# A change to a kernel

A Trainium2 kernel in raw Bass. Each change is traced through the code before it is run; then its result is given, and at the end why.

## The inputs

From the reference program:

~~~python
kernel_name = 'mk_recurrent_d4_jaxref_r8_427dd6'
~~~

The reference program's inputs, by name, type and shape:

~~~text
L0_attn_x: float32 [32, 256, 128]
L0_attn_Wq: float32 [128, 128]
L0_attn_bq: float32 [128]
L0_attn_Wk: float32 [128, 128]
L0_attn_bk: float32 [128]
L0_attn_Wv: float32 [128, 128]
L0_attn_bv: float32 [128]
L0_attn_Wbeta: float32 [128, 16]
L0_attn_bbeta: float32 [16]
L0_attn_Wo: float32 [128, 128]
L0_attn_bo: float32 [128]
L0_ffn_fast_b: float32 [16, 16]
L0_ffn_w_fc: float32 [512, 128]
L0_ffn_w_proj: float32 [128, 512]
L0_ffn_u: float32 [512, 16]
L0_ffn_v: float32 [16, 128]
L0_ffn_gate: float32 []
L1_attn_w_in: float32 [128, 128]
L1_attn_w_out: float32 [128, 128]
L1_attn_w_gate: float32 [128, 128]
L1_attn_b_gate: float32 [128]
L1_attn_log_decay: float32 [64]
L1_attn_frequency: float32 [64]
L1_attn_coupling: float32 [4, 16, 16]
L1_attn_w_mlp1: float32 [512, 128]
L1_attn_b_mlp1: float32 [512]
L1_attn_w_mlp2: float32 [128, 512]
L1_attn_b_mlp2: float32 [128]
L1_attn_ln1_g: float32 [128]
L1_attn_ln1_b: float32 [128]
L1_attn_ln2_g: float32 [128]
L1_attn_ln2_b: float32 [128]
L1_ffn_router_w: float32 [128, 8]
L1_ffn_w1: float32 [8, 128, 512]
L1_ffn_w2: float32 [8, 512, 128]
L1_ffn_bias: float32 [1, 1, 128]
L2_attn_ln1_g: float32 [128]
L2_attn_ln1_b: float32 [128]
L2_attn_in_proj_w: float32 [128, 512]
L2_attn_conv_w: float32 [256, 1, 4]
L2_attn_conv_b: float32 [256]
L2_attn_x_proj_w: float32 [256, 32]
L2_attn_dt_proj_w: float32 [16, 256]
L2_attn_dt_proj_b: float32 [256]
L2_attn_A_log: float32 [256, 16]
L2_attn_D_skip: float32 [256]
L2_attn_out_proj_w: float32 [256, 128]
L2_attn_ln2_g: float32 [128]
L2_attn_ln2_b: float32 [128]
L2_attn_q_w: float32 [128, 128]
L2_attn_k_w: float32 [128, 32]
L2_attn_v_w: float32 [128, 32]
L2_attn_o_w: float32 [128, 128]
L2_attn_ln3_g: float32 [128]
L2_attn_ln3_b: float32 [128]
L2_attn_w1: float32 [128, 512]
L2_attn_w2: float32 [512, 128]
L2_attn_w3: float32 [128, 512]
L2_ffn_W_proj: float32 [128, 128]
L2_ffn_b_proj: float32 [128]
L2_ffn_W_gate: float32 [128, 8]
L2_ffn_W1: float32 [8, 128, 512]
L2_ffn_b1: float32 [8, 512]
L2_ffn_ln1_g: float32 [8, 512]
L2_ffn_ln1_b: float32 [8, 512]
L2_ffn_W2: float32 [8, 512, 128]
L2_ffn_b2: float32 [8, 128]
L2_ffn_ln_g: float32 [128]
L2_ffn_ln_b: float32 [128]
L3_attn_in_proj_w: float32 [512, 128]
L3_attn_in_proj_b: float32 [512]
L3_attn_conv_w: float32 [256, 4]
L3_attn_conv_b: float32 [256]
L3_attn_A_log: float32 [16, 256]
L3_attn_D: float32 [256]
L3_attn_x_proj_w: float32 [96, 256]
L3_attn_dt_proj_w: float32 [256, 64]
L3_attn_dt_proj_b: float32 [256]
L3_attn_out_proj_w: float32 [128, 256]
L3_attn_out_proj_b: float32 [128]
L3_ffn_w_up: float32 [512, 128]
L3_ffn_w_down: float32 [128, 512]
~~~

## The kernel

This version passes the check below. Parts that the changes do not touch are left out, as marked.

~~~python
from contextlib import ExitStack, contextmanager
import concourse.bass as bass
from concourse import mybir
F32 = mybir.dt.float32
BF16 = mybir.dt.bfloat16
ALU = mybir.AluOpType
ACT = mybir.ActivationFunctionType
AX = mybir.AxisListType.X
P = 128
B, T = 32, 256
N = B * T
TILE = 512
# ... lines 13 to 26 left out
    def then(self, ins):
        ins.then_inc(self.sem, 1)
        self.n += 1
        self.eng.wait_ge(self.sem, self.start + self.n)
def tile(i):
    return bass.ds(i * TILE, TILE)
def layernorm(nc, tag, src, dst, const, gain=None, shift=None, rms=None, keep=None):
    with ExitStack() as ctx:
        cen = ctx.enter_context(nc.psum_tensor(tag + "_cen", [P, U, TILE], F32))
        var = ctx.enter_context(nc.psum_tensor(tag + "_var", [P, 2, TILE], F32))
        sq = ctx.enter_context(nc.sbuf_tensor(tag + "_sq", [P, 2, TILE], F32))
        lg = ctx.enter_context(nc.sbuf_tensor(tag + "_lg", [P, 2, TILE], F32))
        ri = ctx.enter_context(nc.sbuf_tensor(tag + "_ri", [P, 2, TILE], F32))
        block, centred, squared, var_ready, log_ready, ri_ready, chain, normed, kept = ctx.enter_context(
            phase(nc, "centred squared var_ready log_ready ri_ready chain normed kept"))
        if keep is not None:
            @block.sync
            def _(sp):
                sp.dma_start(keep, src).then_inc(kept, 16)
                sp.wait_ge(kept, 16)
        @block.tensor
        def _(pe):
            with pe.Fori(0, NT // U) as i:
                for g in range(0, U, 2):
                    for j in (g, g + 1):
                        pe.wait_ge(normed, i * U + j + 1)
                        nc.tensor.matmul(cen[:, j], const["centre"], src[:, tile(i * U + j)],
                                         start=True, stop=True).then_inc(centred, 1)
                    for j in (g, g + 1):
                        pe.wait_ge(squared, i * U + j + 1)
                        pe.wait_ge(log_ready, i * U + j + 1)
                        nc.tensor.matmul(var[:, j % 2], const["mean"], sq[:, j % 2],
                                         start=True, stop=True).then_inc(var_ready, 1)
        @block.scalar
        def _(act):
            act.sem_inc(log_ready, 2)
            with act.Fori(0, NT // U) as i:
                for g in range(0, U, 2):
                    for j in (g, g + 1):
                        act.wait_ge(centred, i * U + j + 1)
                        act.wait_ge(log_ready, i * U + j + 1)
                        nc.scalar.activation(sq[:, j % 2], cen[:, j], ACT.Square).then_inc(squared, 1)
                    for j in (g, g + 1):
                        act.wait_ge(var_ready, i * U + j + 1)
                        nc.scalar.activation(lg[:, j % 2], var[:, j % 2], ACT.Ln,
                                             bias=const["eps_col"]).then_inc(log_ready, 1)
                    for j in (g, g + 1):
                        act.wait_ge(log_ready, i * U + j + 3)
                        act.wait_ge(normed, i * U + j + U - 1)
                        nc.scalar.activation(ri[:, j % 2], lg[:, j % 2], ACT.Exp, scale=-0.5).then_inc(ri_ready, 1)
        @block.vector
        def _(dve):
            dve.sem_inc(normed, U)
            with dve.Fori(0, NT // U) as i:
                ch = Chain(dve, chain, i * U)
                for j in range(U):
                    dve.wait_ge(ri_ready, i * U + j + 1)
                    out = dst(i * U + j) if callable(dst) else dst[:, tile(i * U + j)]
                    two = (lambda ap: ap.rearrange("p (r t) -> p r t", t=T)) if callable(dst) else (lambda ap: ap)
                    last = nc.vector.tensor_tensor(out, two(cen[:, j]), two(ri[:, j % 2]), ALU.mult)
                    if gain is not None:
                        ch.then(last)
                        last = nc.vector.tensor_scalar(out, out, gain, shift, ALU.mult, ALU.add)
                    last.then_inc(normed, 1)
def load(nc, name, pairs):
    with phase(nc, name) as (block, loaded):
        @block.sync
        def _(sp):
            for dst, src in pairs:
                sp.dma_start(dst, src).then_inc(loaded, 16)
            sp.wait_ge(loaded, 16 * len(pairs))
@contextmanager
def weights(nc, groups, name, w):
    src, cols = groups[name]
    with nc.sbuf_tensor(f"w_{name}_{nc.next_id()}", [P, src.shape[1]], F32) as sb:
        load(nc, name + "_loaded", [(sb[:], src)])
        yield {**w, **{k: sb[:, a:b] for k, (a, b) in cols.items()}}
H0, D0 = 16, 8
HL = 4
STEPS = TILE // B
HD = HL * D0
# ... lines 108 to 113 stand in the diff
        proj = ctx.enter_context(nc.psum_tensor("proj", [P, 4, TILE], F32))
        oproj = ctx.enter_context(nc.psum_tensor("oproj", [P, TILE], F32))
        fm = sb("fm", [P, 4, TILE])
        tm = sb("tm", [P, 4, TILE])
        q, k, v, beta = (tm[:, n].rearrange("p (t h d) -> p t h d", h=HL, d=D0) for n in range(4))
        beta = tm[:, 3].rearrange("p (t c) -> p t c", c=HD)[:, :, 0:HL]
        sqk = sb("sqk", [P, STEPS * HL, D0])
        nrm = sb("nrm", [P, STEPS * HL])
# ... lines 122 to 137 stand in the diff
            with pe.Fori(0, NT) as i:
                for n, name in enumerate(("Wq", "Wk", "Wv", "Wbeta")):
                    pe.wait_ge(evacuated, i * 4 + n + 1)
                    nc.tensor.matmul(proj[:, n], w[name], xn[:, tile(i)], start=True, stop=True).then_inc(projected, 1)
                pe.wait_ge(o_ready, i + 1)
                pe.wait_ge(s_ready, i + 1)
                nc.tensor.matmul(oproj[:], w["Wo"], o_fm[:], start=True, stop=True).then_inc(o_projected, 1)
        @block.scalar
        def _(act):
            act.sem_inc(evacuated, 4)
            act.sem_inc(s_ready, 1)
            with act.Fori(0, NT) as i:
                act.wait_ge(turned, i + 1)
                for n, name in enumerate(("bq", "bk", "bv", "bbeta")):
                    act.wait_ge(projected, i * 4 + n + 1)
                    nc.scalar.activation(fm[:, n], proj[:, n], ACT.Identity if n < 3 else ACT.Sigmoid,
                                         bias=w[name]).then_inc(evacuated, 1)
                act.wait_ge(norm2, i + 1)
                nc.scalar.activation(nrm[:], nrm[:], ACT.Sqrt).then_inc(norm1, 1)
                act.wait_ge(o_projected, i + 1)
                nc.scalar.activation(s[:, tile(i)], oproj[:], ACT.Identity, bias=w["bo"]).then_inc(s_ready, 1)
        @block.gpsimd
        def _(pool):
            pool.sem_inc(sq_ready, NS)
# ... lines 162 to 177 stand in the diff
                dve.wait_ge(sq_ready, i * STEPS + NS)
                ins = nc.vector.transpose(tm[:].rearrange("p n c -> p (n c)"), fm[:].rearrange("p n c -> p (n c)"))
                ins.then_inc(turned, 1)
                dve.wait_ge(turned, i + 2)
                kk = k.rearrange("p t h d -> p (t h) d")
                ch.then(nc.vector.tensor_tensor(sqk[:], kk, kk, ALU.mult))
                nc.vector.tensor_reduce(nrm[:], sqk[:], AX, ALU.add).then_inc(norm2, 1)
                nc.vector.tensor_tensor(vb[:], v, beta.unsqueeze(3).broadcast_to([P, STEPS, HL, D0]),
                                        ALU.mult).then_inc(prepared, 1)
                dve.wait_ge(norm1, i + 1)
                ch.then(nc.vector.tensor_scalar_add(nrm[:], nrm[:], 1e-6))
                ch.then(nc.vector.reciprocal(nrm[:], nrm[:]))
                ch.then(nc.vector.tensor_tensor(kk, kk, nrm[:].unsqueeze(2).broadcast_to([P, STEPS * HL, D0]),
                                                ALU.mult))
                ch.then(nc.vector.tensor_tensor(kb[:], k, beta.unsqueeze(3).broadcast_to([P, STEPS, HL, D0]),
                                                ALU.mult))
# ... lines 194 to 211 stand in the diff
                ch.then(nc.vector.transpose(o_fm[:], o_tm[:]))
                dve.sem_inc(o_ready, 1)
def ternary_weights(nc, w, wfc_t, wproj_t):
    with ExitStack() as ctx:
        def sb(name, shape):
            return ctx.enter_context(nc.sbuf_tensor(name, shape, F32))
        fcs = w["w_fc"].rearrange("p (m c) -> p m c", m=4)
        neg = sb("tw_neg", [P, 4, P])
        pos = sb("tw_pos", [P, 4, P])
        sc = sb("tw_sc", [P, 3, 4])
        fbv = sb("tw_fbv", [16, P])
        pst = ctx.enter_context(nc.psum_tensor("tw_pst", [P, 4, P], F32))
        psl = ctx.enter_context(nc.psum_tensor("tw_psl", [P, TILE], F32))
        block, chain, fc_ready, fc_turned, low1, low1s, low2, fc_done, proj_ready, proj_turned = ctx.enter_context(
            phase(nc, "chain fc_ready fc_turned low1 low1s low2 fc_done proj_ready proj_turned"))
        @block.vector
        def _(dve):
            ch = Chain(dve, chain)
            dve.wait_ge(low1, 1)
            nc.vector.tensor_copy(fbv[:], psl[0:16, 0:P]).then_inc(low1s, 1)
            def rows(src, blocks, cols):
                p, n = (x[:].rearrange("p m c -> p (m c)").rearrange("p (m c) -> p m c", m=blocks)
                           for x in (pos, neg))
                mean, half, nhalf = (sc[:, n, 0:blocks] for n in range(3))
                ch.then(nc.vector.tensor_reduce(mean, src, AX, ALU.add, apply_absolute_value=True))
                ch.then(nc.vector.tensor_scalar(mean, mean, 1.0 / cols, EPS, ALU.mult, ALU.max))
                ch.then(nc.vector.tensor_scalar(half, mean, 0.5, None, ALU.mult))
                ch.then(nc.vector.tensor_scalar(nhalf, mean, -0.5, None, ALU.mult))
                for m in range(blocks):
                    ch.then(nc.vector.tensor_scalar(p[:, m], src[:, m], sc[:, 1, m:m + 1], sc[:, 0, m:m + 1],
                                                    ALU.is_gt, ALU.mult))
                    ch.then(nc.vector.tensor_scalar(n[:, m], src[:, m], sc[:, 2, m:m + 1], sc[:, 0, m:m + 1],
                                                    ALU.is_lt, ALU.mult))
                ch.then(nc.vector.tensor_tensor(p, p, n, ALU.subtract))
            rows(fcs, 4, P)
            dve.sem_inc(fc_ready, 1)
            dve.wait_ge(fc_turned, 1)
            ch.then(nc.vector.tensor_copy(wfc_t, pst[:].rearrange("p m c -> p (m c)")))
            dve.wait_ge(low2, 1)
            ch.then(nc.vector.scalar_tensor_tensor(out=wfc_t, in0=psl[:], scalar=w["gate"], in1=wfc_t,
                                                   op0=ALU.mult, op1=ALU.add))
            rows(w["w_proj"].rearrange("p (m c) -> p m c", m=1), 1, 512)
            dve.sem_inc(proj_ready, 1)
            dve.wait_ge(proj_turned, 1)
            ch.then(nc.vector.tensor_copy(wproj_t, pst[:]))
        @block.tensor
        def _(pe):
            nc.tensor.matmul(psl[0:16, 0:P], w["fast_bT"][0:16], w["v"][0:16], start=True, stop=True).then_inc(low1, 1)
            pe.wait_ge(low1s, 1)
            nc.tensor.matmul(psl[:], fbv[:], w["uT"][0:16], start=True, stop=True).then_inc(low2, 1)
            for ready, turned in ((fc_ready, fc_turned), (proj_ready, proj_turned)):
                pe.wait_ge(ready, 1)
                for m in range(4):
                    last = nc.tensor.transpose(pst[:, m], pos[:, m], w["eye"])
                last.then_inc(turned, 1)
LAG = 3
def ffn0(nc, w, wfc_t, wproj_t, xn, s, x, x_out):
    M = 4
    with ExitStack() as ctx:
        def sb(name, shape):
            return ctx.enter_context(nc.sbuf_tensor(name, shape, F32))
        up = ctx.enter_context(nc.psum_tensor("f0_up", [P, 4, TILE], F32))
        down = ctx.enter_context(nc.psum_tensor("f0_down", [P, 2, TILE], F32))
        r = sb("f0_r", [P, 4, TILE])
        r2 = sb("f0_r2", [P, 4, TILE])
        g = sb("f0_g", [P, 2, TILE])
        block, h_ready, relu_ready, r2_ready, y_ready, g_ready, chain, done = ctx.enter_context(
            phase(nc, "h_ready relu_ready r2_ready y_ready g_ready chain done"))
        K = U * M
        @block.tensor
        def _(pe):
            with pe.Fori(0, NT // U) as i:
                for n in range(K + LAG):
                    if n < K:
                        pe.wait_ge(relu_ready, i * K + n + 1)
                        nc.tensor.matmul(up[:, n % 4], wfc_t[:, (n % M) * P:(n % M + 1) * P], xn[:, tile(i * U + n // M)],
                                         start=True, stop=True).then_inc(h_ready, 1)
                    m = n - LAG
                    if m >= 0:
                        pe.wait_ge(r2_ready, i * K + m + 5)
# ... lines 292 to 314 left out
        def _(dve):
            dve.sem_inc(r2_ready, 4)
            dve.sem_inc(done, 2)
            with dve.Fori(0, NT // U) as i:
                for n in range(K + M + 1):
# ... lines 320 to 323 left out
                    if n > M and n % M == 0 or n == K + M:
                        j = n // M - 2 if n < K + M else U - 1
                        ch = Chain(dve, chain, i * U + j)
                        dve.wait_ge(g_ready, i * U + j + 3)
                        at = tile(i * U + j)
                        ch.then(nc.vector.tensor_tensor(g[:, j % 2], g[:, j % 2], s[:, at], ALU.mult))
                        nc.vector.tensor_tensor(
                            x_out.rearrange("p (b t) -> p t b", b=B)[:, bass.ds((i * U + j) * STEPS, STEPS), :],
                            g[:, j % 2].rearrange("p (t b) -> p t b", b=B),
                            x[:, at].rearrange("p (t b) -> p t b", b=B), ALU.add).then_inc(done, 1)
# ... lines 334 to 342 left out
class Marks:
    def __init__(self, eng, sem, start=0):
        self.eng, self.sem, self.start, self.n, self.at = eng, sem, start, 0, {}
    def mark(self, name, ins):
        ins.then_inc(self.sem, 1)
        self.n += 1
        self.at[name] = self.n
    def need(self, name):
        self.eng.wait_ge(self.sem, self.start + self.at[name])
# ... lines 352 to 355 left out
def eigen_tables(nc, w, cos_t, sin_t, decay, wa, wb):
    with ExitStack() as ctx:
        def sb(name, shape):
            return ctx.enter_context(nc.sbuf_tensor(name, shape, F32))
# ... lines 360 to 362 left out
        block, chain, folded, phase_ready, half_ready, mag_ready = ctx.enter_context(
            phase(nc, "chain folded phase_ready half_ready mag_ready"))
# ... lines 365 to 369 left out
        def _(dve):
            ch = Chain(dve, chain)
# ... lines 372 to 376 left out
            ch.then(nc.vector.tensor_scalar(tn[:], tn[:], ROUND, None, ALU.subtract))
# ... lines 378 to 395 left out
def eigen_mixer(nc, w, xnn, xn, x1, cos_t, sin_t, decay, wa, wb):
    G = 2
    with ExitStack() as ctx:
        def sb(name, shape):
            return ctx.enter_context(nc.sbuf_tensor(name, shape, F32))
# ... lines 401 to 406 left out
        block, in_ready, beta_used, gate_ready, z_ready, h_ready, chain, done = ctx.enter_context(
            phase(nc, "in_ready beta_used gate_ready z_ready h_ready chain done"))
        cosb = cos_t.unsqueeze(1).broadcast_to([P, TILE // CH, CH])
        sinb = sin_t.unsqueeze(1).broadcast_to([P, TILE // CH, CH])
# ... lines 411 to 435 left out
        def _(dve):
            dve.sem_inc(beta_used, G)
            dve.sem_inc(done, G)
            with dve.Fori(0, NT // G) as i:
                m = Marks(dve, chain, i * (G * 7))
# ... lines 441 to 466 left out
                for j in range(G):
                    m.need(("g", j))
                    at = tile(i * G + j)
                    nc.vector.tensor_tensor(x1[:, at], gate[:, j], xn[:, at], ALU.add).then_inc(done, 1)
def silu_mlp(nc, tag, w_up, b_up, w_down, b_down, x_in, x1):
    M = 4
    K = U * M
    with ExitStack() as ctx:
# ... lines 475 to 477 left out
        block, up_ready, h_ready, down_ready, done = ctx.enter_context(
            phase(nc, "up_ready h_ready down_ready done"))
# ... lines 480 to 505 left out
        def _(dve):
            dve.sem_inc(done, 2)
            with dve.Fori(0, NT // U) as i:
                for j in range(U):
                    dve.wait_ge(down_ready, (i * U + j + 1) * M + 4)
                    at = tile(i * U + j)
                    nc.vector.scalar_tensor_tensor(out=x1[:, at], in0=down[:, j % 2], scalar=b_down, in1=x1[:, at],
                                                   op0=ALU.add, op1=ALU.add).then_inc(done, 1)
E8 = 8
NBLK = N // P
def route(nc, tag, w, router, x_in, topk, capacity, slots, x_slots, weight=None):
    with ExitStack() as ctx:
        def sb(name, shape, dt=F32):
            return ctx.enter_context(nc.sbuf_tensor(tag + name, shape, dt))
# ... lines 520 to 529 left out
        block, logits, chain, exp_in, exp_done, mask_ready, counted, zeroed, filled = ctx.enter_context(
            phase(nc, "logits chain exp_in exp_done mask_ready counted zeroed filled"))
        n_slots = E8 * topk * capacity
        def over_e(ap):
            return ap.unsqueeze(2).broadcast_to([P, NBLK, E8])
        iota = w["iota8"].unsqueeze(1).broadcast_to([P, NBLK, E8])
# ... lines 536 to 562 left out
        def _(dve):
            ch = Chain(dve, chain)
            V = nc.vector
            dve.wait_ge(logits, 1)
            ch.then(V.tensor_reduce(mx[:], ps_l[:], AX, ALU.max))
            ch.then(V.tensor_tensor(t1[:], ps_l[:], over_e(mx[:]), ALU.subtract))
            dve.sem_inc(exp_in, 1)
            dve.wait_ge(exp_done, 1)
            ch.then(V.tensor_reduce(mx[:], sc[:], AX, ALU.add))
            ch.then(V.reciprocal(mx[:], mx[:]))
            ch.then(V.tensor_tensor(sc[:], sc[:], over_e(mx[:]), ALU.mult))
            for k in range(topk):
                ch.then(V.tensor_reduce(mx[:], sc[:], AX, ALU.max))
                ch.then(V.tensor_tensor(t1[:], sc[:], over_e(mx[:]), ALU.is_equal))
                ch.then(V.tensor_tensor(t1[:], t1[:], iota, ALU.mult))
                ch.then(V.tensor_reduce(ix[:], t1[:], AX, ALU.min))
# ... lines 579 to 585 left out
                ch.then(V.tensor_tensor(run[:], run[:], tot[:], ALU.subtract))
# ... lines 587 to 593 left out
                ch.then(V.tensor_reduce(ix[:], run[:], AX, ALU.add))
# ... lines 595 to 601 left out
def dispatch(nc, tag, w, x_in, tok, slots, x_slots):
    with ExitStack() as ctx:
        ps = ctx.enter_context(nc.psum_tensor(tag + "_ps", [P, 4, 4, P], F32))
        block, turned, copied, sent = ctx.enter_context(phase(nc, "turned copied sent"))
# ... lines 606 to 608 left out
        def _(pe):
            for b in range(NBLK):
# ... lines 611 to 613 left out
                if b % 4 == 3:
                    mm.then_inc(turned, 1)
        @block.vector
        def _(dve):
            for g in range(NBLK // 4):
                dve.wait_ge(turned, g + 1)
                nc.vector.tensor_copy(tok[:, g * 4:g * 4 + 4], ps[:, g % 4]).then_inc(copied, 1)
        @block.gpsimd
        def _(pool):
            for b in range(NBLK):
                pool.wait_ge(copied, b // 4 + 1)
                for k in range(choices):
                    at = slots[:, k * NBLK + b:k * NBLK + b + 1]
                    nc.gpsimd.indirect_dma_start(x_slots, bass.IndirectOffsetOnAxis(ap=at, axis=0), tok[:, b], None,
                                                 bounds_check=last_slot, oob_is_err=False).then_inc(sent, 16)
            pool.wait_ge(sent, choices * NBLK * 16)
def experts_gelu(nc, w1, w2, eye, x_slots, y_slots):
    M = 4
    TPE = x_slots.shape[0] // (E8 * TILE)
    with ExitStack() as ctx:
        def sb(name, shape, dt=F32):
            return ctx.enter_context(nc.sbuf_tensor("xg_" + name, shape, dt))
# ... lines 636 to 642 left out
        (block, turned, xf_ready, up_ready, gelu_ready, down_ready, y_ready, *rings) = ctx.enter_context(phase(
            nc, "turned xf_ready up_ready gelu_ready down_ready y_ready x_in0 x_in1 x_in2 x_in3 y_out0 y_out1"))
# ... lines 645 to 648 left out
        def _(sp):
            with sp.Fori(0, TPE) as i:
                for e in range(E8):
                    sp.wait_ge(turned, i * E8 + e + 1)
# ... lines 653 to 664 left out
        def _(pe):
            def turn_tile(i, e):
# ... lines 667 to 670 left out
                mm.then_inc(turned, 1)
# ... lines 672 to 703 left out
        def _(dve):
            V = nc.vector
            dve.sem_inc(turned, 4)
            def copy_x(i, e):
                dve.wait_ge(turned, i * E8 + e + 5)
# ... lines 709 to 721 left out
def collect_gated(nc, w, y_slots, slots, weight, tok0, tok1, s, x):
    with ExitStack() as ctx:
# ... lines 724 to 726 left out
        block, zeroed, chain, summed, turned, silu_ready, done, *fetched = ctx.enter_context(
            phase(nc, "zeroed chain summed turned silu_ready done " + names))
        last_slot = y_slots.shape[0] - 1
        @block.gpsimd
        def _(pool):
            pool.wait_ge(zeroed, 2)
            for b in range(NBLK):
                for k, tok in enumerate((tok0, tok1)):
                    at = slots[:, k * NBLK + b:k * NBLK + b + 1]
                    nc.gpsimd.indirect_dma_start(tok[:, b], None, y_slots, bass.IndirectOffsetOnAxis(ap=at, axis=0),
                                                 bounds_check=last_slot, oob_is_err=False).then_inc(fetched[b // 4], 16)
        @block.tensor
        def _(pe):
            for n in range(NBLK // 4):
# ... lines 741 to 745 left out
                mm.then_inc(turned, 1)
        @block.scalar
        def _(act):
            for n in range(NBLK // 4):
                act.wait_ge(turned, n + 1)
# ... lines 751 to 755 left out
        def _(dve):
            V = nc.vector
            ch = Chain(dve, chain)
            for tok in (tok0, tok1):
                V.memset(tok.rearrange("p b c -> p (b c)"), 0.0).then_inc(zeroed, 1)
            def finish(n):
                at = slice(n * TILE, (n + 1) * TILE)
                dve.wait_ge(silu_ready, n + 1)
                ch.then(V.tensor_tensor(g[:, n % 2], g[:, n % 2], s[:, at], ALU.mult))
                V.tensor_tensor(x[:, at], x[:, at], g[:, n % 2], ALU.add).then_inc(done, 1)
            for n in range(NBLK // 4):
                dve.wait_ge(fetched[n], 2 * 4 * 16)
                bs = slice(n * 4, n * 4 + 4)
                for k, tok in enumerate((tok0, tok1)):
                    by = weight[:, k * NBLK + n * 4:k * NBLK + n * 4 + 4].unsqueeze(2).broadcast_to([P, 4, P])
# ... lines 771 to 775 left out
def layer1(nc, w0, groups, x, xn, s, x_slots, y_slots):
# ... lines 777 to 779 left out
        def sb(name, shape, dt=F32):
            return ctx.enter_context(nc.sbuf_tensor("l1_" + name, shape, dt))
# ... lines 782 to 790 left out
    with ExitStack() as ctx:
        w = ctx.enter_context(weights(nc, groups, "route", w0))
        w = ctx.enter_context(weights(nc, groups, "experts1", w))
        slots = ctx.enter_context(nc.sbuf_tensor("l1_slots", [P, 2 * NBLK], mybir.dt.uint32))
# ... lines 795 to 804 left out
PAD = TAPS - 1
# ... lines 806 to 817 left out
def mamba_weights(nc, w, once, l3, hp, wconv, a_neg, diag_y, diag_d, sel, conv_bias, corr):
    with ExitStack() as ctx:
        raw = ctx.enter_context(nc.sbuf_tensor(f"mw{3 if l3 else 2}_raw", [P, TAPS * DI + 2 * NSTATE * P], F32))
        block, chain, a_exp, ready, raw_ready = ctx.enter_context(phase(nc, "chain a_exp ready raw_ready"))
# ... lines 822 to 834 left out
        def _(dve):
            V = nc.vector
            ch = Chain(dve, chain)
# ... lines 838 to 865 left out
def mamba(nc, w, once, l3, hp, res, out):
    with ExitStack() as ctx:
        def sb(name, shape, dt=F32):
            return ctx.enter_context(nc.sbuf_tensor(("m3_" if l3 else "m2_") + name, shape, dt))
# ... lines 870 to 880 left out
        ps_w = ctx.enter_context(nc.psum_tensor(f"mb{3 if l3 else 2}_w", [P, 2, TILE], F32))
# ... lines 882 to 898 left out
        (block, xs_in, xs_fixed, xs_ready, gate_in, sg_ready, bc_in, bc_split, low_in, bcf_ready, low_ready, dt_in, sp_step,
         sp_ready, dt_ready, dtx_ready, b_ready, c_ready, bsb_ready, csb_ready, da_ready, u_ready, h_ready,
         hc_ready, y_used, made, yg_ready, out_ready, x_done, chain) = ctx.enter_context(phase(
             nc, "xs_in xs_fixed xs_ready gate_in sg_ready bc_in bc_split low_in bcf_ready low_ready dt_in sp_step sp_ready "
             "dt_ready dtx_ready b_ready c_ready bsb_ready csb_ready da_ready u_ready h_ready hc_ready y_used "
             "made yg_ready out_ready x_done chain"))
# ... lines 905 to 1085 left out
        def _(pool):
            pool.sem_inc(u_ready, 2)
            def step(i, par):
                pool.wait_ge(dtx_ready, i + 1)
                for g in range(GROUPS):
                    pool.wait_ge(bsb_ready, i * GROUPS + g + 1)
                    for h in range(2):
                        pool.wait_ge(h_ready, i * UNITS + g * 2 + h + 1)
                        slot = (g * 2 + h) % RING
                        nc.gpsimd.tensor_tensor(u[:, slot], bsb[:, g % 2],
                                                dtx[:, par, h].unsqueeze(1).broadcast_to([P, SG, TILE]),
# ... lines 1097 to 1101 left out
        def _(dve):
# ... lines 1103 to 1106 left out
            def pieces(a, par, m):
                def fix(h):
                    def run():
                        dve.wait_ge(xs_in, 2 * a + 1 + h)
                        at = rows(ps_w[:, h])[:, :, 0:PAD]
                        V.tensor_tensor(at, at, corr[:, h].unsqueeze(1).broadcast_to([P, RT, PAD]), ALU.add)\
                            .then_inc(xs_fixed, 1)
                    return run
                def split():
# ... lines 1116 to 1120 left out
                    m.mark("r1", V.tensor_tensor(rest[64:], bcf[64:], bct[64:, par], ALU.subtract))
# ... lines 1122 to 1124 left out
                    m.mark("r2", V.tensor_tensor(rest[96:], rest[96:], bct[96:, par], ALU.subtract))
# ... lines 1126 to 1182 left out
            def step(i, par, first, more):
                ahead = pieces(i + 1, 1 - par, Marks(dve, chain, i * 6 + 6)) if more else {}
# ... lines 1185 to 1201 left out
            for group in pieces(0, 0, Marks(dve, chain, 0)).values():
# ... lines 1203 to 1215 left out
def attention_inputs(nc, w, h, q, v_all):
    with ExitStack() as ctx:
        def sb(name, shape):
            return ctx.enter_context(nc.sbuf_tensor("ai_" + name, shape, F32))
# ... lines 1220 to 1222 left out
        prod = sb("prod", [P, 4, TILE])
        vt = sb("vt", [P, TILE])
        block, in_ready, rotated, added, v_in, v_copied, v_turned, v_done = ctx.enter_context(
            phase(nc, "in_ready rotated added v_in v_copied v_turned v_done"))
# ... lines 1227 to 1247 left out
        def _(dve):
            dve.sem_inc(rotated, 4)
            with dve.Fori(0, NT) as i:
                dve.wait_ge(added, i * 2)
                for n, name in enumerate(("q_cos", "q_sin", "k_cos", "k_sin")):
                    dve.wait_ge(in_ready, i * 4 + n + 1)
                    nc.vector.tensor_tensor(rows(prod[:, n]), rows(ps[:, n]),
                                            w[name].unsqueeze(1).broadcast_to([P, RT, T]), ALU.mult).then_inc(rotated, 1)
        @block.gpsimd
        def _(pool):
            with pool.Fori(0, NT) as i:
                pool.wait_ge(rotated, i * 4 + 6)
                nc.gpsimd.tensor_tensor(q[:, tile(i)], prod[:, 0], prod[:, 1], ALU.add).then_inc(added, 1)
                pool.wait_ge(rotated, i * 4 + 8)
                pool.wait_ge(v_in, i + 1)
                nc.gpsimd.tensor_tensor(h[:, tile(i)], prod[:, 2], prod[:, 3], ALU.add).then_inc(added, 1)
def attention(nc, w, q, k, v_all, x):
    G = 4
    BLK = G * RT * 2
    HALVES = NKV * 2
    CU = [(n, g, kb) for n in range(BLK) for g in range(NKV) for kb in range(n % 2 + 1)]
# ... lines 1269 to 1282 left out
    STEPS = max(out_at) + 1
    divide_at = {sums_at_u + c: (n, c) for sums_at_u, n in sums_at.items() for c in range(QPK)}
    with ExitStack() as ctx:
        def sb(name, shape, dt=F32):
            return ctx.enter_context(nc.sbuf_tensor("at_" + name, shape, dt))
# ... lines 1288 to 1292 left out
        ps_w = ctx.enter_context(nc.psum_tensor("at_ps_w", [P, TILE], F32))
# ... lines 1294 to 1303 left out
        (block, consts, filled, spread_in, qm_ready, kv_ready, s_ready, max_ready, turned, less_max, c_ready, exp_ready, v_ready,
         ov_ready, sums_in, rc_ready, on_ready, out_ready, x_done) = ctx.enter_context(phase(
             nc, "consts filled spread_in qm_ready kv_ready s_ready max_ready turned less_max c_ready exp_ready v_ready "
# ... lines 1307 to 1312 left out
        def _(pe):
# ... lines 1314 to 1318 left out
            def scores(ii, h):
# ... lines 1320 to 1325 left out
                at, keys = slice(32 * g, 32 * g + 32), (n % 2 + 1) * P
                nc.tensor.matmul(ps_s[:, h % 2, :, 0:keys], eyeb[:, 0], maskb[:, :, T - keys:T], start=True, stop=False)
                for c in range(2):
                    mm = nc.tensor.matmul(ps_s[:, h % 2, c, 0:keys], qm[at, slot, cp * 2 + c, col:col + P],
                                          kt[at, slot, row:row + keys], start=False, stop=c == 1)
                mm.then_inc(s_ready, 1)
            def turn(ii, n):
# ... lines 1333 to 1336 left out
                mm.then_inc(turned, 1)
            def scores_t(ii, u):
                n, g, kb = CU[u]
# ... lines 1340 to 1343 left out
                at, diagonal = slice(32 * g, 32 * g + 32), kb == n % 2
                mm = nc.tensor.matmul(ps_c[:, u % 2], kt[at, slot, row + kb * P:row + (kb + 1) * P],
                                      qm[at, slot, :, col:col + P], start=True, stop=not diagonal)
# ... lines 1347 to 1349 left out
            def values(ii, u):
                n, g, kb = CU[u]
# ... lines 1352 to 1354 left out
                nc.tensor.matmul(ps_v[:], vt[:, place(n)[0], n % 4 // 2 * 2 + kb, g], pt[:, u % 4],
# ... lines 1356 to 1368 left out
            with pe.Fori(0, NT // G) as ii:
# ... lines 1370 to 1375 left out
                for u in range(STEPS):
# ... lines 1377 to 1393 left out
        def _(act):
# ... lines 1395 to 1398 left out
            with act.Fori(0, NT // G) as ii:
                for c, bank in enumerate((flat(ps_c[:, 0]), flat(ps_c[:, 1]), flat(ps_t[:]), flat(ps_x[:]))):
                    copy_q(ii, 0, c, bank)
                for u in range(STEPS):
# ... lines 1403 to 1414 left out
        def _(pool):
            pool.wait_ge(consts, 3)
            with pool.Fori(0, NT // G) as ii:
                for j in range(G):
                    i = ii * G + j
                    pool.wait_ge(ov_ready, i * 4)
                    nc.gpsimd.tensor_tensor(kt[:, j % 2], k[:, tile(i)], w["ones_rows"].broadcast_to([P, TILE]), ALU.add)
# ... lines 1422 to 1426 left out
        def _(dve):
# ... lines 1428 to 1431 left out
            V.tensor_copy(maskb[:, :, P:T], w["causal"].unsqueeze(1).broadcast_to([P, 2, P])).then_inc(consts, 1)
            V.tensor_copy(eyeb[:], w["eye"].unsqueeze(1).broadcast_to([P, QPK, P])).then_inc(consts, 1)
# ... lines 1434 to 1441 left out
            def biggest(ii, h):
                n, g, cp = h // HALVES, h % HALVES // 2, h % 2
                dve.wait_ge(s_ready, ii * BLK * HALVES + h + 1)
                V.tensor_reduce(mx[:, cp * 2:cp * 2 + 2, 32 * g], ps_s[:, h % 2, :, 0:(n % 2 + 1) * P], AX, ALU.max)\
                    .then_inc(max_ready, 1)
            def subtract(ii, n):
                slot, col, _row = place(n)
                dve.wait_ge(turned, ii * BLK + n + 1)
                V.tensor_tensor(qm[:, slot, :, col:col + P], qm[:, slot, :, col:col + P], ps_t[:], ALU.subtract)\
# ... lines 1451 to 1461 left out
            with dve.Fori(0, NT // G) as ii:
                for h in range(HALVES):
                    biggest(ii, h)
                subtract(ii, 0)
                for u in range(STEPS):
                    for h in max_at.get(u, ()):
                        biggest(ii, h)
                    if u in turn_at:
                        subtract(ii, turn_at[u])
                    if u in divide_at:
                        divide(ii, *divide_at[u])
                    if u in out_at:
                        j = out_at[u]
                        dve.wait_ge(out_ready, ii * G + j + 1)
                        at = tile(ii * G + j)
                        V.tensor_tensor(x[:, at], ps_w[:], x[:, at], ALU.add).then_inc(x_done, 1)
def gated_mlp(nc, w, h, x):
    M = 4
    K = U * M
    with ExitStack() as ctx:
# ... lines 1482 to 1485 left out
        block, up_ready, silu_ready, gated, down_ready, done = ctx.enter_context(
            phase(nc, "up_ready silu_ready gated down_ready done"))
# ... lines 1488 to 1518 left out
        def _(dve):
            dve.sem_inc(gated, 2)
            dve.sem_inc(done, 2)
            with dve.Fori(0, NT // U) as i:
                for n in range(K + lag + 1):
# ... lines 1524 to 1528 left out
                    if m > 0 and m % M == 0:
                        j = m // M - 1
                        dve.wait_ge(down_ready, (i * U + j + 1) * M + 4) if m < K else None
                        at = tile(i * U + j)
                        nc.vector.tensor_tensor(x[:, at], down[:, j % 2], x[:, at], ALU.add).then_inc(done, 1) \
                            if m < K else None
                dve.wait_ge(down_ready, (i * U + U) * M + 4)
                at = tile(i * U + U - 1)
                nc.vector.tensor_tensor(x[:, at], down[:, (U - 1) % 2], x[:, at], ALU.add).then_inc(done, 1)
# ... lines 1538 to 1540 left out
        block, ready, done = ctx.enter_context(phase(nc, "ready done"))
# ... lines 1542 to 1554 left out
def centre_experts(nc, w, w1, b1c):
    with ExitStack() as ctx:
        ps = ctx.enter_context(nc.psum_tensor("ce_ps", [P, E8, 4], F32))
        mean = ctx.enter_context(nc.sbuf_tensor("ce_mean", [P, E8], F32))
        block, chain, ready = ctx.enter_context(phase(nc, "chain ready"))
# ... lines 1560 to 1563 left out
        def _(dve):
            V = nc.vector
            ch = Chain(dve, chain)
            wv = w1.rearrange("p (e f) -> p e f", e=E8)
            ch.then(V.tensor_reduce(mean[:], wv, AX, ALU.add))
            ch.then(V.tensor_scalar(mean[:], mean[:], 1.0 / 512, None, ALU.mult))
            ch.then(V.tensor_tensor(wv, wv, mean[:].unsqueeze(2).broadcast_to([P, E8, 512]), ALU.subtract))
            dve.wait_ge(ready, 1)
            ch.then(V.tensor_reduce(mean[:], ps[:], AX, ALU.add))
            ch.then(V.tensor_scalar(mean[:], mean[:], 0.25, None, ALU.mult))
            ch.then(V.tensor_tensor(b1c[:].rearrange("p (e m) -> p e m", m=4), w["b1"].rearrange("p (e m) -> p e m", m=4),
                                    mean[:].unsqueeze(2).broadcast_to([P, E8, 4]), ALU.subtract))
def collect(nc, w, y_slots, slots, tok, y):
    with ExitStack() as ctx:
        ps = ctx.enter_context(nc.psum_tensor("cl_ps", [P, 4, 4, P], F32))
        names = " ".join(f"fetched{g}" for g in range(NBLK // 4))
        block, zeroed, turned, copied, *fetched = ctx.enter_context(phase(nc, "zeroed turned copied " + names))
# ... lines 1581 to 1589 left out
        def _(pe):
            for b in range(NBLK):
# ... lines 1592 to 1596 left out
                if b % 4 == 3:
                    mm.then_inc(turned, 1)
        @block.vector
        def _(dve):
            nc.vector.memset(tok[:].rearrange("p b c -> p (b c)"), 0.0).then_inc(zeroed, 1)
            for g in range(NBLK // 4):
                dve.wait_ge(turned, g + 1)
                nc.vector.tensor_copy(y[:, g * TILE:(g + 1) * TILE], ps[:, g % 4].rearrange("p b c -> p (b c)"))\
                    .then_inc(copied, 1)
def experts_norm(nc, w, w1, b1c, w2, x_slots, y_slots):
    M = 4
    TPE = x_slots.shape[0] // (E8 * TILE)
    with ExitStack() as ctx:
        def sb(name, shape, dt=F32):
            return ctx.enter_context(nc.sbuf_tensor("xl_" + name, shape, dt))
# ... lines 1612 to 1623 left out
        (block, turned, xf_ready, up_ready, sq_ready, var_ready, lg_ready, ri_ready, hn_ready, hg_ready,
         down_ready, y_ready, *rings) = ctx.enter_context(phase(
             nc, "turned xf_ready up_ready sq_ready var_ready lg_ready ri_ready hn_ready hg_ready "
# ... lines 1627 to 1631 left out
        def _(sp):
            with sp.Fori(0, TPE) as i:
                for e in range(E8):
                    v = i * E8 + e
                    sp.wait_ge(turned, v + 1)
# ... lines 1637 to 1648 left out
        def _(pe):
            def turn_tile(i, e):
# ... lines 1651 to 1655 left out
                mm.then_inc(turned, 1)
# ... lines 1657 to 1668 left out
            with pe.Fori(0, TPE) as i:
                turn_tile(i, 0)
                for e in range(E8):
# ... lines 1672 to 1677 left out
                    for m in range(M):
                        pe.wait_ge(sq_ready, v * M + m + 1)
# ... lines 1680 to 1689 left out
        def _(act):
            act.sem_inc(hg_ready, 4)
            act.sem_inc(down_ready, 4)
            with act.Fori(0, TPE) as i:
                for e in range(E8):
                    v = i * E8 + e
                    act.wait_ge(var_ready, v)
                    for m in range(M):
                        n = e * M + m
                        act.wait_ge(up_ready, v * M + m + 1)
                        nc.scalar.activation(sq[:, m], up[:, m], ACT.Square, bias=b1c[:, n:n + 1]).then_inc(sq_ready, 1)
# ... lines 1701 to 1712 left out
        def _(dve):
            V = nc.vector
            dve.sem_inc(hn_ready, 4)
            dve.sem_inc(turned, 4)
            def copy_x(i, e):
                dve.wait_ge(turned, i * E8 + e + 5)
                V.tensor_copy(xf[:, e % 2], turn[:]).then_inc(xf_ready, 1)
            def add_bias(i, e):
# ... lines 1721 to 1726 left out
                V.tensor_tensor(yo[:, e % 2], down[:, e % 2],
                                w["eb2"][:, e * P:(e + 1) * P].unsqueeze(1).broadcast_to([P, 4, P]), ALU.add)\
# ... lines 1729 to 1744 left out
def gate_with(nc, tag, x_old, s, g_old, x, x_out=None):
    with ExitStack() as ctx:
# ... lines 1747 to 1749 left out
        block, silu_ready, chain, done, stored, *ins = ctx.enter_context(phase(nc, "silu_ready chain done stored " + names))
# ... lines 1751 to 1757 left out
        if x_out is not None:
            @block.gpsimd
            def _(pool):
                with pool.Fori(0, NT // U) as i:
                    pool.wait_ge(done, i * U + 2 * U)
                    at = bass.ds(i * (U * TILE), U * TILE)
                    pool.dma_start(x_out[:, at], x[:, at]).then_inc(stored, 16)
# ... lines 1765 to 1772 left out
        def _(dve):
            dve.sem_inc(done, U)
            with dve.Fori(0, NT // U) as i:
                for j in range(U):
                    ch = Chain(dve, chain, i * U + j)
# ... lines 1778 to 1781 left out
def layer2(nc, w0, groups, r0, r1, x_d, g_d, x_slots, y_slots):
    x, xn = r0[:, 0:N], r1[:, 0:N]
    layernorm(nc, "ln2", x, xn, w0, keep=x_d)
    with ExitStack() as ctx:
# ... lines 1786 to 1788 left out
        slots = ctx.enter_context(nc.sbuf_tensor("l2_slots", [P, NBLK], mybir.dt.uint32))
# ... lines 1790 to 1813 left out
def ternary(nc, tag, w, pairs):
    with ExitStack() as ctx:
# ... lines 1816 to 1819 left out
        block, chain, summed, averaged = ctx.enter_context(phase(nc, "chain summed averaged"))
# ... lines 1821 to 1825 left out
        def _(dve):
            V = nc.vector
            ch = Chain(dve, chain)
            for n, (src, dst) in enumerate(pairs):
                ch.then(V.tensor_reduce(ab[:, n:n + 1], src, AX, ALU.add, apply_absolute_value=True))
# ... lines 1831 to 1834 left out
            for n, (src, dst) in enumerate(pairs):
                ch.then(V.tensor_scalar(neg[:], src, th[:, 1, n:n + 1], None, ALU.is_lt))
                ch.then(V.scalar_tensor_tensor(out=dst, in0=src, scalar=th[:, 0, n:n + 1], in1=neg[:],
                                               op0=ALU.is_gt, op1=ALU.subtract))
# ... lines 1839 to 1841 left out
        def sb(name, shape):
            return ctx.enter_context(nc.sbuf_tensor("f3_" + name, shape, F32))
# ... lines 1844 to 1926 left out
def copy_padded(nc, src, dst):
    with phase(nc, "copied") as (block, copied):
        @block.vector
        def _(dve):
            for i in range(4):
                at = slice(i * B // 4, (i + 1) * B // 4)
                nc.vector.tensor_copy(padded(dst)[:, at, PAD:], src.rearrange("p (b t) -> p b t", t=T)[:, at])\
# ... lines 1934 to 1956 left out
def layer0_pieces(np, a):
    def padded_heads(m):
        out = np.zeros((m.shape[0], 4, 32), np.float32)
        out[:, :, 0:HL] = m.reshape(m.shape[0], 4, HL)
# ... lines 1961 to 2033 left out
def layer2_pieces(np, a):
# ... lines 2035 to 2043 left out
    def at_rows(m, axis=1):
        out = np.zeros((m.shape[0], P) if axis else (P, m.shape[1]), np.float32)
        out[(slice(None), rows.reshape(-1)) if axis else (rows.reshape(-1),)] = m
# ... lines 2047 to 2076 left out
def pack(np, pieces):
    cols, at, n = {}, [], 0
    for name, piece in pieces.items():
# ... lines 2080 to 2083 left out
        at.append(full)
    return np.ascontiguousarray(np.concatenate(at, axis=1)), cols
# ... lines 2086 to 2136 left out
~~~

## The check

Each version is built for the chip and then run in the instruction-level simulator with its race detector on. The run must end, and the outputs must be finite and agree with the reference within bounds. A version can fail by a data race, a semaphore race, a deadlock, NaN or inf, wrong values, a read of memory that it has not written, or a refusal by the build. The simulator fills memory that was never written with NaN and refuses most reads of bytes that still belong to an earlier tile.

## Change 1, to the kernel above

~~~diff
--- before.py
+++ after.py
@@ -108,6 +108,7 @@
 ST = HL * D0 * D0
 NS = 4
 def delta_rule(nc, w, xn, s):
+    HH = HL // 2
     with ExitStack() as ctx:
         def sb(name, shape):
             return ctx.enter_context(nc.sbuf_tensor(name, shape, F32))
@@ -122,16 +123,16 @@
         kb = sb("kb", [P, STEPS, HL, D0])
         vb = sb("vb", [P, STEPS, HL, D0])
         state = sb("state", [P, NS, HL, D0, D0])
-        prod = sb("prod", [P, HL * D0, D0])
+        prod = sb("prod", [P, HL, D0, D0])
         outer = sb("outer", [P, HL, D0, D0])
-        pred = sb("pred", [P, HL * D0])
+        pred = sb("pred", [P, HL, D0])
         upd = sb("upd", [P, HL, D0])
         sq_q = sb("sq_q", [P, STEPS, HL * D0, D0])
         o_tm = sb("o_tm", [P, TILE])
         o_fm = sb("o_fm", [P, TILE])
-        (block, projected, evacuated, turned, norm2, norm1, prepared, chain, state_ready, sq_ready, o_ready,
+        (block, projected, evacuated, turned, norm2, norm1, prepared, chain, stepped, state_ready, sq_ready, o_ready,
          o_projected, s_ready) = ctx.enter_context(phase(
-             nc, "projected evacuated turned norm2 norm1 prepared chain state_ready sq_ready o_ready "
+             nc, "projected evacuated turned norm2 norm1 prepared chain stepped state_ready sq_ready o_ready "
              "o_projected s_ready"))
         @block.tensor
         def _(pe):
@@ -162,16 +163,16 @@
             with pool.Fori(0, NT) as i:
                 pool.wait_ge(o_ready, i)
                 for t in range(STEPS):
-                    pool.wait_ge(state_ready, i * STEPS + t + 2)
+                    pool.wait_ge(state_ready, (i * STEPS + t + 2) * 2)
                     nc.gpsimd.tensor_tensor(
                         sq_q[:, t].rearrange("p (h d) e -> p h d e", h=HL), state[:, (t + 1) % NS],
                         q[:, t].unsqueeze(2).broadcast_to([P, HL, D0, D0]), ALU.mult).then_inc(sq_ready, 1)
         @block.vector
         def _(dve):
             dve.sem_inc(turned, 1)
-            nc.vector.memset(state[:, 0], 0.0).then_inc(state_ready, 1)
-            dve.wait_ge(state_ready, 1)
-            links = 6 + 4 * STEPS + 1
+            nc.vector.memset(state[:, 0], 0.0).then_inc(state_ready, 2)
+            dve.wait_ge(state_ready, 2)
+            links = 7
             with dve.Fori(0, NT) as i:
                 ch = Chain(dve, chain, i * links)
                 dve.wait_ge(evacuated, i * 4 + 8)
@@ -194,18 +195,32 @@
                 dve.wait_ge(prepared, i + 1)
                 for t in range(STEPS):
                     old, new = state[:, t % NS], state[:, (t + 1) % NS]
-                    ch.then(nc.vector.tensor_tensor(
-                        prod[:].rearrange("p (h d) e -> p h d e", h=HL), old,
-                        kb[:, t].unsqueeze(2).broadcast_to([P, HL, D0, D0]), ALU.mult))
-                    ch.then(nc.vector.tensor_reduce(pred[:], prod[:], AX, ALU.add))
-                    ch.then(nc.vector.tensor_tensor(upd[:].rearrange("p h d -> p (h d)"),
-                                                    vb[:, t].rearrange("p h d -> p (h d)"), pred[:], ALU.subtract))
-                    ch.then(nc.vector.tensor_tensor(
-                        outer[:], upd[:].unsqueeze(3).broadcast_to([P, HL, D0, D0]),
-                        k[:, t].unsqueeze(2).broadcast_to([P, HL, D0, D0]), ALU.mult))
-                    dve.wait_ge(sq_ready, i * STEPS + t + 1)
-                    nc.vector.tensor_tensor(new, old, outer[:], ALU.add).then_inc(state_ready, 1)
-                    dve.wait_ge(state_ready, i * STEPS + t + 2)
+                    n = i * STEPS + t
+                    for f in range(2):
+                        at = slice(f * HH, (f + 1) * HH)
+                        dve.wait_ge(state_ready, n * 2 + f + 1)
+                        nc.vector.tensor_tensor(prod[:, at], old[:, at],
+                                                kb[:, t, at].unsqueeze(2).broadcast_to([P, HH, D0, D0]),
+                                                ALU.mult).then_inc(stepped, 1)
+                    for f in range(2):
+                        at = slice(f * HH, (f + 1) * HH)
+                        dve.wait_ge(stepped, n * 8 + f + 1)
+                        nc.vector.tensor_reduce(pred[:, at], prod[:, at], AX, ALU.add).then_inc(stepped, 1)
+                    for f in range(2):
+                        at = slice(f * HH, (f + 1) * HH)
+                        dve.wait_ge(stepped, n * 8 + 2 + f + 1)
+                        nc.vector.tensor_tensor(upd[:, at], vb[:, t, at], pred[:, at], ALU.subtract).then_inc(stepped, 1)
+                    for f in range(2):
+                        at = slice(f * HH, (f + 1) * HH)
+                        dve.wait_ge(stepped, n * 8 + 4 + f + 1)
+                        nc.vector.tensor_tensor(outer[:, at], upd[:, at].unsqueeze(3).broadcast_to([P, HH, D0, D0]),
+                                                k[:, t, at].unsqueeze(2).broadcast_to([P, HH, D0, D0]),
+                                                ALU.mult).then_inc(stepped, 1)
+                    dve.wait_ge(sq_ready, n + 1)
+                    for f in range(2):
+                        at = slice(f * HH, (f + 1) * HH)
+                        dve.wait_ge(stepped, n * 8 + 6 + f + 1)
+                        nc.vector.tensor_tensor(new[:, at], old[:, at], outer[:, at], ALU.add).then_inc(state_ready, 1)
                 dve.wait_ge(sq_ready, (i + 1) * STEPS + NS)
                 ch.then(nc.vector.tensor_reduce(o_tm[:], sq_q[:].rearrange("p t h e -> p (t h) e"), AX, ALU.add))
                 dve.wait_ge(o_projected, i)
~~~

### Trace

1. The diff, hunk by hunk.
 - `HH = HL // 2`, which is 2.
 - `prod` becomes [P, HL, D0, D0] and `pred` [P, HL, D0]; byte counts stay at 256 and 32 floats per partition. A semaphore `stepped` joins the tuple and the name string.
 - Pool's wait becomes `(i * STEPS + t + 2) * 2` on `state_ready`.
 - The memset of `state[:, 0]` increments `state_ready` by 2, and DVE waits for 2. `links` becomes 7.
 - The step body becomes five stages, each run for two halves f = 0, 1 of the HL axis. Four stages count on `stepped`, the last on `state_ready`; the closing wait of each step is gone.

2. Names and space. In both the tuple and the string, `stepped` sits between `chain` and `state_ready`, so each name meets its own semaphore. The phase now names 14 semaphores, while the phase in `mamba` names 30. Buffers do not grow.

3. Does 7 fit the chain? STEPS = 512/32 = 16, and the old value was 6 + 64 + 1 = 71. Links outside the steps are: `sqk` product, `tensor_scalar_add`, `reciprocal`, the `kk` product, `kb`, then the `o_tm` reduce and the `o_fm` transpose. That is 5 + 2 = 7; the four per step left with the old body. Trip i = 1 starts at 7, and its first link waits for 8, exactly the next increment.

4. `stepped` values. Each step makes 2 (prod) + 2 (reduce) + 2 (upd) + 2 (outer) = 8 increments.
 - n = 0: reduces wait for 1 and 2, upd for 3 and 4, outer for 5 and 6, the state add for 7 and 8. Each is the count at which the same half of the preceding stage has completed.
 - n = 17 (i = 1, t = 1): base 136; the first reduce waits for 137, the last add for 144.
 - n = 255: base 2040, last wait 2048. `dispatch` already waits for `choices * NBLK * 16`, with NBLK = 64, so counts of this scale are not new if two choices are used; the count of choices is not printed there.
 Can another increment meet a partial wait? All increments of `stepped` come from DVE instructions, and the Trainium skill's PSUM page states that the VectorE queue is strict FIFO, with engine-attached updates firing on completion. `Marks.need` uses the same form of intermediate count on DVE. The k-th increment is therefore one definite instruction.

5. `state_ready` values. The memset gives 2; before step n the total reaches 2 + 2n. At n = 0, halves wait for 1 and 2, already met by `dve.wait_ge(state_ready, 2)`. At n = 1 they wait for 3 and 4: the add of half 0 makes 3, the add of half 1 makes 4. At n = 255 the waits are 511 and 512, both from step 254. Pool at step n waits for 2n + 4: 4 at n = 0, which needs both halves of the first add; 514 at the last, which is 2 + 512. Pool therefore reads whole states only.

6. Read-after-write without the closing wait. Prod half 0 of step n+1 may start while the add of half 1 of step n still runs. It reads `old[:, 0:2]`, elements 0 to 127 of that slot; the add writes `new[:, 2:4]`, elements 128 to 255. The bytes are disjoint, and `dve.wait_ge(state_ready, n * 2 + f + 1)` orders the half being read. The VectorE page warns that the DRAIN alone does not protect a read after write; each dependent pair here has a semaphore wait.

7. Write-after-read on the temporaries. Could prod half 0 of step n+1 overwrite bytes that the reduce of step n still reads? Its wait needs add half 0 of step n, which waited for outer half 0, which waited for upd half 0, which waited for that reduce. Half 1 follows the same path through 2n + 4. `pred`, `upd` and `outer` are overwritten further down, after the same completion. The outer product in particular comes after the new prod half, itself past the add that read the old `outer` half.

8. The state ring. The add of step n writes slot (n+1) % 4, which Pool read at step n − 4. `dve.wait_ge(sq_ready, n + 1)` needs 4 initial plus n − 3 products, that is Pool steps 0 to n − 4. At n = 4 it needs 5, Pool's step 0. DVE's own read of that slot as `old` was at step n − 3, ended by the add chain. One wait stands ahead of both halves, so half 1 is covered.

9. Across trips. The next trip's transpose rewrites `tm`, and later `kb` and `vb`. Is the last add or outer still open? Before the reduce into `o_tm` stands `dve.wait_ge(sq_ready, (i + 1) * STEPS + NS)`: at i = 0 it needs 20, all 16 Pool products, the last of which needed `state_ready` 34 = 2 + 32. So every step instruction and every Pool read of `q` has ended. That takes over from the removed wait.

10. Shapes. `kb[:, t, at]` is [P, 2, 8]; `unsqueeze(2)` gives [P, 2, 1, 8], broadcast to [P, 2, 8, 8], matching `old[:, at]`. The reduce over X takes [P, 2, 8, 8] to [P, 2, 8], the shape of `pred[:, at]`: the sum over e as before. `vb[:, t, at]` and `upd[:, at]` match. The outer product uses `unsqueeze(3)` for upd and `unsqueeze(2)` for k, as in the old full form. The two slices cover heads 0–1 and 2–3, so every element of each buffer is written before being read. Arithmetic and order of sums per element are unchanged. All operands start on partition 0, all are fp32 in SBUF.

11. Can a compute instruction raise a semaphore by 2? The overview says compute semaphores go by 1, while the printed code raises them by more only through `sem_inc(log_ready, 2)`. The overview's phrase reads as the contrast to the DMA's required 16, and `then_inc` takes a count. It does not state that a larger count on an engine instruction is refused, so a small build risk remains here.

12. Waits on register expressions such as `n * 8 + 6 + f + 1` with n = i·16 + t have a precedent in `(i * U + j + 1) * M + 4`. No engine waits on something behind its own wait: Pool's step n needs DVE's adds of n, the `sq_ready` wait right before DVE's add needs Pool only up to n − 4, and the wait for `(i + 1) * STEPS + NS` at the trip's end needs Pool products whose adds DVE has already issued.

13. Weighing. No ordering or value fault emerged. The riskiest access is the read of `old[:, at]` for half 0 beside the unfinished add of half 1; `dve.wait_ge(state_ready, n * 2 + f + 1)` together with the disjoint halves closes it. The remaining doubt is the increment of 2 on the memset. The forecast is a pass.

Verdict before the run: it passes the check (chance of passing: 90 in 100).

### Result

The version passed the check.

## Why change 1 passed

A near version failed with a data race:

~~~text
RaceCondition: Single-core race (core 0)
READ(sqk) without proper synchronization with prior op WRITE(sqk) which is DVE instruction #189, but this READ is only synchronized with DVE instructions through #188.
Prior Instruction I-559 : DVE TensorTensor wait:S[turned_344]>=R[DVE_tmp_556] out=[dt.float32@sqk_set:[[512, 128], [1, 512]]] in=[dt.float32@tm_set+512:[[2048, 128], [1, 512]], dt.float32@tm_set+512:[[2048, 128], [1, 512]]] op=AluOpType.mult  update:S[chain_344]++1
[cut]
~~~

From that version to this one:

~~~diff
--- before.py
+++ after.py
@@ -173,5 +173,5 @@
             nc.vector.memset(state[:, 0], 0.0).then_inc(state_ready, 2)
             dve.wait_ge(state_ready, 2)
-            links = 6
+            links = 7
             with dve.Fori(0, NT) as i:
                 ch = Chain(dve, chain, i * links)
~~~

The easiest place to break is the count of chain links. `ch = Chain(dve, chain, i * links)` restarts from `i * links` on each trip, and `then` waits for `self.start + self.n`. The rule comes from the code: `links` must equal the `ch.then` calls in one trip. The change removes the four chained calls per step, leaving five before the step loop and two after it, seven in all. `links = 7` keeps this right: trip 1 starts at 7 and its first link waits for 8.

With `links = 6`, trip 1 would start at 6 and its first link would wait for 7, a value trip 0 has already reached. `ch.then(nc.vector.tensor_tensor(sqk[:], kk, kk, ALU.mult))` then holds nothing back. The message says so: I-559, the multiply that writes `sqk` and updates `chain`, is DVE instruction #189, and the read is ordered only through #188. The reader is likely `nc.vector.tensor_reduce(nrm[:], sqk[:], AX, ALU.add)`; the message does not name it.

The halves stay ordered by `dve.wait_ge(state_ready, n * 2 + f + 1)` and the `stepped` waits, and ring reuse by `dve.wait_ge(sq_ready, n + 1)`. Versions without those lines were not run.

The trace in hindsight. The forecast was right. Step 3 decided it, by counting 5 + 2 = 7 links and checking that trip 1 waits for 8; that is the line the near version got wrong.

Step 2 is false: "14 semaphores" is 13, and "`mamba` names 30" is 29. Step 11 is false where it says more than 1 is raised "only through `sem_inc(log_ready, 2)`": `act.sem_inc(evacuated, 4)` and `dve.sem_inc(r2_ready, 4)` are printed too.

Step 4's comparison with `dispatch` rested on a number of choices that is not printed. The result settles step 11's doubt for the build and simulator: `then_inc(state_ready, 2)` was accepted. It proves nothing about the chip.

To carry over. When a change removes or adds chained instructions inside a loop whose waits start at trip number times a constant, recount the increments per trip against that constant and test the first wait of the second trip.
